# A change to a kernel

A Trainium2 kernel in raw Bass. Each change is traced through the code before it is run; then its result is given, and at the end why.

## The inputs

From the reference program:

~~~python
kernel_name = 'mk_seq_postln_d1_jaxref_r8_49c300'
~~~

The reference program's inputs, by name, type and shape:

~~~text
L0_attn_x: float32 [32, 256, 128]
L0_attn_wq: float32 [128, 128]
L0_attn_wk: float32 [128, 128]
L0_attn_wv: float32 [128, 128]
L0_attn_wo: float32 [128, 128]
L0_attn_bo: float32 [128]
L0_ffn_w1_w: float32 [512, 128]
L0_ffn_w1_s: float32 [512]
L0_ffn_w2_w: float32 [512, 128]
L0_ffn_w2_s: float32 [512]
L0_ffn_h1_w: float32 [512, 512]
L0_ffn_h1_s: float32 [512]
L0_ffn_h2_w: float32 [512, 512]
L0_ffn_h2_s: float32 [512]
L0_ffn_w3_w: float32 [128, 512]
L0_ffn_w3_s: float32 [128]
~~~

## The kernel

This version passes the check below. Parts that the changes do not touch are left out, as marked.

~~~python
from contextlib import ExitStack
import numpy as np
import concourse.bass as bass
from concourse import mybir
F32 = mybir.dt.float32
F32R = mybir.dt.float32r
BF16 = mybir.dt.bfloat16
ACT = mybir.ActivationFunctionType
ALU = mybir.AluOpType
AX_X = mybir.AxisListType.X
AX_XY = mybir.AxisListType.XY
P = 128
BATCH = 32
SEQ = 256
D = 128
HEADS = 16
DH = D // HEADS
BLK = SEQ // P
HALF = HEADS // 2
GROUP = 4
VCOLS = 32
HID = 512
KT = HID // P
CHUNK = 512
CB = CHUNK // P
CHUNKS = BATCH * SEQ // CHUNK
EPS = 1e-5
RAW_BUFS = 4
N_PIECES = 11
DMA = 16
PARTS = 3
MPARTS = 2
TERMS = 6
STACK = TERMS * DH
GROUPS = 2
TILE = P // GROUPS
HG = HEADS // GROUPS
HH = HG // 2
KA = STACK + 4
MROW = KA
KB = KA + MPARTS
OCOLS = VCOLS // 2
SLOTS = BLK * HEADS
SPILLS = 5
XT_BUFS = 6
def slopes():
    start = 2.0 ** (-2.0 ** (-(np.log2(HEADS) - 3)))
    return [float(np.float32(start * start ** i)) for i in range(HEADS)]
def wait(eng, sem, value):
    if not isinstance(value, int) or value > 0:
        eng.wait_ge(sem, value)
def wait_apart(eng, sem, value, passed):
    wait(eng, sem, value)
    if not isinstance(value, int):
        eng.sem_inc(passed, 1)
AT = {"v": 2, "wo": 2, "pv 3": 4, "max 0": 6, "turn o": 6, "pv 0": 6, "turn norm": 9, "pv 1": 9, "qk": 12, "max 1": 12, "pv 2": 15}
AHEAD = 4
STACKS = 4
A_USES = [use for k in range(HEADS) for use in (k, *(n for n in ("wo", "turn o") if AT[n] == k))]
B_USES = [use for k in range(HEADS) for use in (k, *(n for n in ("v", "max 0", "turn norm", "qk", "max 1") if AT[n] == k))]
A_BANKS, B_BANKS = 3, 4
def packed(h):
    j, g = divmod(h, GROUP)
    return j // 2 * HALF + g * 2 + j % 2
def a_slot(t, k):
    n = k + AHEAD
    return t + 1 + n // HEADS, n % HEADS
def live(index, count):
    return not isinstance(index, int) or 0 <= index < count
def a_bank(t, use):
    return (t * len(A_USES) + A_USES.index(use)) % A_BANKS
def b_bank(t, use):
    return (t * len(B_USES) + B_USES.index(use)) % B_BANKS
def a_batch(t, use):
    return t - {"wo": 2, "turn o": 1}[use] if isinstance(use, str) else a_slot(t, use)[0]
def b_batch(t, use):
    return t + {"v": 0, "max 0": 1, "max 1": 1, "turn norm": -1, "qk": 4}[use] if isinstance(use, str) else t
def last_use(t, use, uses, banks, batch, first):
    at = t * len(uses) + uses.index(use) - banks
    while at >= first * len(uses):
        t, n = divmod(at, len(uses))
        if live(batch(t, uses[n]), BATCH):
            return t, uses[n]
        at -= banks
    return None
def drive(eng, step, first, loop_from, loop_to, last, unroll):
    for t in range(first, loop_from):
        step(t, t % unroll)
    with eng.Fori(0, (loop_to - loop_from) // unroll, 1) as i:
        for u in range(unroll):
            step(i * unroll + (loop_from + u), (loop_from + u) % unroll)
    for t in range(loop_to, last + 1):
        step(t, t % unroll)
class Carried:
    def __init__(self, nc, ctx):
        def sb(name, shape, dt=F32):
            return ctx.enter_context(nc.sbuf_tensor(name, shape, dt))
        def sem(name):
            return ctx.enter_context(nc.semaphore(name))
        self.id_sb = sb("id_sb", [P, P])
        self.minus_half = sb("minus_half", [P, CB])
        self.x_in = sb("x_in", [P, CB, D])
        self.x_parts = sb("x_parts", [P, 2, CHUNK], F32R)
        self.sc = sb("sc", [P, 4, KT])
        self.sc3 = sb("sc3", [P, 1])
        self.lo_max = sb("lo_max", [P, N_PIECES])
        self.has_lo = sb("has_lo", [P, N_PIECES])
        self.flag = sb("flag", [1, 1])
        self.res = [sb(f"res{i}", [P, BLK, D]) for i in range(2)]
        self.meanvar = [sb(f"meanvar{i}", [P, BLK, 2]) for i in range(2)]
        self.vareps = sb("vareps", [P, BLK])
        self.rstd = sb("rstd", [P, BLK])
        self.x1_sb = [sb(f"x1_sb{i}", [P, BLK, D]) for i in range(2)]
# ... lines 114 to 116 left out
        self.ps_a = [ctx.enter_context(nc.psum_tensor(f"ps_a{i}", [P, 512], F32)) for i in range(A_BANKS)]
        self.ps_b = [ctx.enter_context(nc.psum_tensor(f"ps_b{i}", [P, 512], F32)) for i in range(B_BANKS)]
        self.ps_o = ctx.enter_context(nc.psum_tensor("ps_o", [P, 512], F32))
        self.sem = sem
        self.xin_landed, self.scales_landed = sem("xin_landed"), sem("scales_landed")
        self.xT_done, self.x_hi, self.x_lo = sem("xT_done"), sem("x_hi"), sem("x_lo")
        self.flag_set, self.stats_done = sem("flag_set"), sem("stats_done")
        self.eps_done, self.rstd_done = sem("eps_done"), sem("rstd_done")
        self.x1_done, self.x1_stored = sem("x1_done"), sem("x1_stored")
# ... lines 126 to 138 left out
def load_chunk(sp, x1_dram, c, dst, signal):
    for n in range(CHUNK // SEQ):
        sp.dma_start(dst[:, n * BLK:(n + 1) * BLK, :],
                     x1_dram.rearrange("(c n) p a d -> c p n a d", n=CHUNK // SEQ)[c, :, n, :, :]).then_inc(signal, DMA)
class Tail:
    pass
def attention(nc, block, wts, x, xT, wqT, wkT, wvT, woT, bo, qscale, ident, eye, corner, rows, x1_dram, qk_dram, raw_w, scales,
              carried):
    slope = slopes()
    with ExitStack() as ctx:
        def sb(name, shape, dt=F32):
            return ctx.enter_context(nc.sbuf_tensor(name, shape, dt))
# ... lines 151 to 154 left out
        stats_done, x1_done, x1_stored = carried.stats_done, carried.x1_done, carried.x1_stored
# ... lines 156 to 172 left out
        xb_sb = [sb(f"xb_sb{i}", [P, BLK, D]) for i in range(2)]
        neg_sb = sb("neg_sb", [P, 2, P])
        negmax = neg_sb[:, :, 0:BLK * HALF].rearrange("p n (g h a) -> p n g h a", g=GROUPS, h=HH)
        max_f = [sb(f"max_f{i}", [BLK * HALF, P]) for i in range(2)]
        mrow = [sb(f"mrow{i}", [BLK * HALF, MPARTS, P], BF16) for i in range(2)]
        o_sb = sb("o_sb", [P, 2, SEQ])
        recip = sb("recip", [P, SLOTS])
        o_norm = sb("o_norm", [P, BLK, D])
        oT_sb = sb("oT_sb", [P, SEQ])
        bn6 = sb("bn6", [P, BLK, 6])
        ones = sb("ones", [P, VCOLS])
        raw = sb("raw", [P, RAW_BUFS, HID])
        ps_a, ps_b = carried.ps_a, carried.ps_b
        ps_o = carried.ps_o[:].rearrange("p (n t) -> p n t", n=2)
        tail = Tail()
        qk_const_landed = sem("qk_const_landed")
        const_landed, late_landed = sem("const_landed"), sem("late_landed")
        const_set, wq_scaled = sem("const_set"), sem("wq_scaled")
        rows_landed = sem("rows_landed")
        rows_laid = [sem(f"rows_laid{i}") for i in range(STACKS)]
        v_laid = sem("v_laid")
        xT_landed, x_landed = sem("xT_landed"), sem("x_landed")
        qk_done, qk_copied, qk_first, qk_left = sem("qk_done"), sem("qk_copied"), sem("qk_first"), sem("qk_left")
        qk_second, qk_split = sem("qk_second"), sem("qk_split")
        spilled = sem("spilled")
        stacked = [[sem(f"stacked{i}_{half}") for half in range(2)] for i in range(2)]
        v_done, v_copied = sem("v_done"), sem("v_copied")
        scores_a, max_done = sem("scores_a"), sem("max_done")
        mT_done, m_copied, m_first, m_split = sem("mT_done"), sem("m_copied"), sem("m_first"), sem("m_split")
        m_landed = [sem(f"m_landed{i}") for i in range(2)]
        scores_b, exp_done = sem("scores_b"), sem("exp_done")
        pv_done, o_copied = sem("pv_done"), sem("o_copied")
        o_turned, recip_done, normed = sem("o_turned"), sem("recip_done"), sem("normed")
        oT_done, oT_copied = sem("oT_done"), sem("oT_copied")
        wo_done, res_done = sem("wo_done"), sem("res_done")
        bn_done, xb_done = sem("bn_done"), sem("xb_done")
        neg_set = sem("neg_set")
        ones_set, lo_marked, lo_counted = sem("ones_set"), sem("lo_marked"), sem("lo_counted")
        raw_landed, raw_split = [sem(f"raw_landed{i}") for i in range(RAW_BUFS)], sem("raw_split")
        raw_hi, lo_seen = sem("raw_hi"), sem("lo_seen")
        FIRST, LAST = -4, BATCH + 1
        X_BANK = next(i for i in range(A_BANKS) if all(
            a_bank(t, use) != i for t, use in ((BATCH, "wo"), (BATCH, "turn o"), (BATCH + 1, "wo"))))
        pieces = []
        for (hi, lo), src in zip(wts, raw_w):
            kt, n = src.shape[1:]
            for a in range(0, kt, HID // n):
                pieces.append(tuple(w[:, a:a + HID // n, :] for w in (hi, lo, src)))
        PIECE_FIRST = 2
        piece_at = range(PIECE_FIRST, PIECE_FIRST + N_PIECES)
        assert len(pieces) == N_PIECES
        def raw_piece(n):
            width = pieces[n][2].shape[2]
            return raw[:, n % RAW_BUFS, :].rearrange("p (k n) -> p k n", n=width)
        N_CONST, N_QK_CONST, N_LATE = 3, 3, 3
        FLAG_AT = PIECE_FIRST + N_PIECES + 2
        tail.o_copied, tail.exp_done, tail.oT_copied, tail.normed, tail.res_done = o_copied, exp_done, oT_copied, normed, res_done
        tail.ps_s, tail.ps_x, tail.ps_y = (carried.ps_o, ps_a[X_BANK]), ps_a[a_bank(BATCH, "turn o")], ps_a[a_bank(BATCH + 1, "wo")]
        last_norm = b_bank(BATCH, "turn norm")
        tail.ps_r = [ps_b[(last_norm + 1 + o) % B_BANKS] for o in range(KT)]
        @block.sync
        def _(sp):
            sp.dma_start(xT_sb[0][:], xT[0]).then_inc(xT_landed, DMA)
            sp.dma_start(wk_sb[:], wkT).then_inc(qk_const_landed, DMA)
            sp.dma_start(rows_sb, rows).then_inc(rows_landed, DMA)
            def spill(b, par):
                parts, terms = qk_sb[par], qk_dram[par].rearrange("n r d h t -> n (d h) r t")
                wait(sp, qk_first, b + 1)
                sp.dma_start(terms[1, :, 0:3, :],
                             parts[:, 0, 1, :].unsqueeze(1).broadcast_to([P, 3, SEQ])).then_inc(spilled, DMA)
                wait(sp, qk_second, b + 1)
                sp.dma_start(terms[1, :, 3:5, :],
                             parts[:, 1, 1, :].unsqueeze(1).broadcast_to([P, 2, SEQ])).then_inc(spilled, DMA)
                sp.dma_start(terms[0, :, 3:5, :], parts[:, 0:2, 0, :]).then_inc(spilled, DMA)
                wait(sp, qk_split, b + 1)
                sp.dma_start(terms[0, :, 0:3, :], parts[:, 0:3, 0, :]).then_inc(spilled, DMA)
                sp.dma_start(terms[:, :, 5, :].rearrange("n p t -> p n t"),
                             parts.rearrange("p r n t -> p (r n) t")[:, 0:6:5, :]).then_inc(spilled, DMA)
            def stack(b, half):
                src = qk_dram[b % 2].rearrange("n r d (g h j) t -> h g (r d) n (j t)", g=GROUPS, h=2)
                for g in range(GROUPS):
                    dst = qk_stack[b % STACKS][g * TILE:g * TILE + STACK, :, half * HH:(half + 1) * HH, :]
                    sp.dma_start(dst.rearrange("p n j t -> p n (j t)"), src[half, g]).then_inc(stacked[b % 2][half], DMA)
            def max_rows(b, i, hf):
                wait(sp, m_split, b * 2 + hf + 1)
                for r in range(MPARTS):
                    dst = qk_stack[i][MROW + r:P:TILE, 0, hf * HH:(hf + 1) * HH, :]
                    sp.dma_start(dst.rearrange("g h (b q) -> g (h b) q", b=BLK),
                                 mrow[hf][:, r, :]).then_inc(m_landed[hf], DMA)
            def step(t, s):
# ... lines 263 to 270 left out
                    sp.dma_start(xT_sb[(t + 5) % XT_BUFS][:], xT[t + 5]).then_inc(xT_landed, DMA)
                if live(t - 3, BATCH):
                    wait(sp, x1_done, t - 2)
                    wait(sp, x1_stored, (t - 3) * DMA)
                    sp.dma_start(x1_dram[t - 3], x1_sb[1 - par][:]).then_inc(x1_stored, DMA)
                if live(t, BATCH):
                    wait(sp, xb_done, t - 1)
                    wait(sp, x_landed, t * DMA)
                    sp.dma_start(x_sb[par][:], x[t].rearrange("(a p) d -> p a d", p=P)).then_inc(x_landed, DMA)
                if t == -1:
                    max_rows(0, 0, 0)
                if live(t + 3, BATCH):
                    for half in range(2):
                        wait(sp, stacked[1 - par][half], (t + 3) // 2 * GROUPS * DMA)
                    spill(t + 3, 1 - par)
                if live(t + 1, BATCH) and t >= 0:
                    max_rows(t + 1, (s + 1) % STACKS, 0)
                if live(t + 3, BATCH):
                    wait(sp, spilled, (t + 4) * SPILLS * DMA)
                    wait(sp, scores_b, t * HEADS)
                    if t + 3 < STACKS:
                        sp.wait_ge(rows_laid[t + 3], 2)
                    stack(t + 3, 0)
                    if t + 3 == 0:
                        stack(0, 1)
                if t == BATCH - 1:
                    for i in range(4):
                        sp.dma_start(carried.sc[:, i, :], scales[i]).then_inc(carried.scales_landed, DMA)
                    sp.dma_start(carried.sc3[:], scales[4]).then_inc(carried.scales_landed, DMA)
                    load_chunk(sp, x1_dram, 0, carried.x_in, carried.xin_landed)
                if t == BATCH:
                    sp.wait_ge(carried.xT_done, 1)
                    load_chunk(sp, x1_dram, 1, carried.x_in, carried.xin_landed)
            for t in range(FIRST, LAST + 1):
                step(t, t % STACKS)
                if t == FIRST + 1:
                    for dst, src in ((wv_sb, wvT), (wo_sb, woT), (bo_sb, bo)):
                        sp.dma_start(dst[:], src).then_inc(late_landed, DMA)
        @block.tensor
        def _(pe):
            def take_a(t, use):
                before = last_use(t, use, A_USES, A_BANKS, a_batch, FIRST)
                if before is not None:
                    b = a_batch(*before)
                    if before[1] == "wo":
                        wait(pe, res_done, b + 1)
                    elif before[1] == "turn o":
                        wait(pe, normed, b + 1)
                    else:
                        wait(pe, max_done, b * HEADS + a_slot(*before)[1] + 1)
                return ps_a[a_bank(t, use)]
            def take_b(t, use):
                before = last_use(t, use, B_USES, B_BANKS, b_batch, FIRST)
                if before is not None:
                    b = b_batch(*before)
                    if before[1] == "v":
                        wait(pe, v_copied, b + 1)
                    elif before[1] == "turn norm":
                        wait(pe, oT_copied, b + 1)
                    elif before[1] == "qk":
                        wait(pe, qk_copied, b + 1)
                    elif isinstance(before[1], str):
                        wait(pe, m_copied, b * 2 + int(before[1][-1]) + 1)
                    else:
                        wait(pe, exp_done, b * HEADS + before[1] + 1)
                return ps_b[b_bank(t, use)]
            def score_max(ps, i, h, qb, side):
                g, j = h % GROUPS, h // GROUPS
                rows_of, at = slice(g * TILE, g * TILE + KA), qb * P + side * TILE
                pe.matmul(ps[side * TILE:(side + 1) * TILE, qb * SEQ:(qb + 1) * SEQ], q_stack[i][rows_of, j, at:at + TILE],
                          k_stack[i][rows_of, j, :], start=(qb == 0), stop=False, skip_group_check=True)
            def score_exp(ps, i, k, kb, side):
                h = k ^ 1
                g, j = h % GROUPS, h // GROUPS
                rows_of, at = slice(g * TILE, g * TILE + KB), kb * P + side * TILE
                pe.matmul(ps[side * TILE:(side + 1) * TILE, kb * SEQ:(kb + 1) * SEQ], k_stack[i][rows_of, j, at:at + TILE],
                          q_stack[i][rows_of, j, :], start=(kb == 0), stop=False, skip_group_check=True)
            def add_corner(ps, g, turned, sub):
                rows_of, side = slice(g * TILE, (g + 1) * TILE), slice(sub * TILE, (sub + 1) * TILE)
                out = ps[side, :].rearrange("p (b c) -> p b c", c=P)[:, 0:4:3, side]
                return pe.matmul(out, eye_sb[rows_of, :], corner_sb[rows_of, 2 * turned + sub, :, :], start=False,
                                 stop=True, skip_group_check=True)
            def scores(t, s, k):
                b_a, h_a = a_slot(t, k)
                i_a = (s + (1 if k < HEADS - AHEAD else 2)) % STACKS
                in_a, in_b = live(b_a, BATCH), live(t, BATCH)
                if in_a:
                    if h_a % HALF == 0:
                        wait(pe, stacked[b_a % 2][h_a // HALF], (b_a // 2 + 1) * GROUPS * DMA)
                    to_a = take_a(t, k)
                if in_b:
                    if k % HALF == 0:
                        wait(pe, m_landed[k // HALF], (t + 1) * MPARTS * DMA)
                    to_b = take_b(t, k)
                for half in range(BLK):
                    for side in range(2):
                        if in_a:
                            score_max(to_a, i_a, h_a, half, side)
                        if in_b:
                            score_exp(to_b, s, k, half, side)
                for sub in range(2):
                    if in_a:
                        mm_a = add_corner(to_a, h_a % GROUPS, 0, sub)
                    if in_b:
                        mm_b = add_corner(to_b, (k ^ 1) % GROUPS, 1, sub)
                if in_a:
                    mm_a.then_inc(scores_a, 1)
                if in_b:
                    mm_b.then_inc(scores_b, 1)
            def pv(b, par, j):
                if j == 0:
                    wait(pe, v_copied, b + 1)
# ... lines 383 to 395 left out
            def turn_max(t, hf):
                wait(pe, max_done, (t + 1) * HEADS + (hf + 1) * HALF)
                ps = take_b(t, f"max {hf}")
                if t < 0:
                    pe.wait_ge(neg_set, 1)
                pe.transpose(ps[:, 0:P], neg_sb[:, hf, :], id_sb[:]).then_inc(mT_done, 1)
            def project_v(t):
                wait(pe, xT_landed, (t + 1) * DMA)
                ps = take_b(t, "v")
                for tb in range(BLK):
                    mm = pe.matmul(ps[:, tb * D:(tb + 1) * D], xT_sb[t % XT_BUFS][:, tb * P:(tb + 1) * P],
                                   wv_sb[:], start=True, stop=True, skip_group_check=True)
                mm.then_inc(v_done, 1)
            def project_out(t):
                wait(pe, oT_copied, t - 1)
                ps = take_a(t, "wo")
                for qb in range(BLK):
                    mm = pe.matmul(ps[:, qb * D:(qb + 1) * D], oT_sb[:, qb * P:(qb + 1) * P], wo_sb[:],
                                   start=True, stop=True, skip_group_check=True)
                mm.then_inc(wo_done, 1)
                if t == FLAG_AT:
                    pe.wait_ge(ones_set, 1)
                    pe.wait_ge(lo_marked, 1)
                    pe.matmul(ps[0:VCOLS, SEQ:SEQ + N_PIECES], ones[:], has_lo[:], start=True, stop=True,
                              skip_group_check=True).then_inc(lo_counted, 1)
            def turn_o(t):
                wait(pe, o_copied, t)
                ps = take_a(t, "turn o")
                for qb in range(BLK):
                    for j in range(2):
                        mm = pe.transpose(ps[:, (qb * 2 + j) * P:(qb * 2 + j + 1) * P],
                                          o_sb[:, j, qb * P:(qb + 1) * P], id_sb[:])
                mm.then_inc(o_turned, 1)
            def turn_norm(t):
                wait(pe, normed, t)
                ps = take_b(t, "turn norm")
                for qb in range(BLK):
                    mm = pe.transpose(ps[:, qb * P:(qb + 1) * P], o_norm[:, qb, :], id_sb[:])
                mm.then_inc(oT_done, 1)
            def project_qk(t):
                wait(pe, xT_landed, (t + 5) * DMA)
                if t == FIRST:
                    pe.wait_ge(wq_scaled, 1)
                ps = take_b(t, "qk")
                for n, w in enumerate((wqs_sb, wk_sb)):
                    mm = pe.matmul(ps[:, n * SEQ:(n + 1) * SEQ], w[:], xT_sb[(t + 4) % XT_BUFS][:], start=True, stop=True,
                                   skip_group_check=True)
                mm.then_inc(qk_done, 1)
            def step(t, s):
                par = s % 2
                if t == FIRST + 2:
                    pe.wait_ge(const_landed, N_CONST * DMA)
                    pe.wait_ge(const_set, 2)
                if t == 0:
                    pe.wait_ge(late_landed, N_LATE * DMA)
                if t == BATCH:
                    pe.wait_ge(carried.xin_landed, CHUNK // SEQ * DMA)
                    pe.wait_ge(max_done, BATCH * HEADS)
                    for a in range(CB):
                        mm = pe.transpose(ps_a[X_BANK][:, a * P:(a + 1) * P], carried.x_in[:, a, :], id_sb[:])
                    mm.then_inc(carried.xT_done, 1)
                for k in range(HEADS):
                    scores(t, s, k)
                    if k == AT["v"] and live(t, BATCH):
                        project_v(t)
                    if k == AT["wo"] and live(t - 2, BATCH):
                        project_out(t)
                    if k == (3 if t < 0 else AT["max 0"]) and live(t + 1, BATCH):
                        turn_max(t, 0)
                    if k == AT["turn o"] and live(t - 1, BATCH - 1):
                        turn_o(t)
                    if k == AT["turn norm"] and live(t - 1, BATCH - 1):
                        turn_norm(t)
                    if k == AT["qk"] and live(t + 4, BATCH):
                        project_qk(t)
                    if k == AT["max 1"] and live(t + 1, BATCH):
                        turn_max(t, 1)
                    if k == AT["pv 3"] and live(t - 1, BATCH):
                        pv(t - 1, 1 - par, 3)
                    for j in range(3):
                        if k == AT[f"pv {j}"] and live(t, BATCH):
                            pv(t, par, j)
            for t in range(FIRST, BATCH + 1):
                step(t, t % STACKS)
            tail.turn_o, tail.turn_norm, tail.project_out = turn_o, turn_norm, project_out
        @block.scalar
        def _(act):
            def copy_max(t, hf):
                wait(act, mT_done, (t + 1) * 2 + hf + 1)
                wait(act, m_split, t * 2 + hf + 1)
                nc.scalar.activation(max_f[hf][:], ps_b[b_bank(t, f"max {hf}")][0:BLK * HALF, 0:P],
                                     ACT.Copy).then_inc(m_copied, 1)
            def copy_oT(t):
                wait(act, oT_done, t)
                wait(act, wo_done, t - 1)
                nc.scalar.activation(oT_sb[:], ps_b[b_bank(t, "turn norm")][:, 0:SEQ], ACT.Copy).then_inc(oT_copied, 1)
            def lay_rows(i, n):
                nc.scalar.activation(qk_stack[i][:, n, :, :], rows_sb[:, n, :].unsqueeze(1).broadcast_to([P, HG, SEQ]),
                                     ACT.Copy).then_inc(rows_laid[i], 1)
            def step(t, s):
                par = s % 2
                if t == BATCH:
                    act.wait_ge(carried.xT_done, 1)
                    nc.scalar.activation(carried.x_parts[:, 0, :], ps_a[X_BANK][:], ACT.Copy).then_inc(carried.x_hi, 1)
                for k in range(HEADS):
                    if live(t, BATCH):
                        h = k ^ 1
                        wait(act, scores_b, t * HEADS + k + 1)
                        if k % GROUP == 0:
                            wait(act, pv_done, t * 4 + k // GROUP - 1)
                        nc.scalar.activation(probs[:, h % HALF, :], ps_b[b_bank(t, k)][:], ACT.Exp,
                                             scale=slope[h]).then_inc(exp_done, 1)
                    if k == 2 and live(t, BATCH):
                        wait(act, v_done, t + 1)
                        wait(act, pv_done, (t - 1) * 4)
                        if t < 2:
                            act.wait_ge(v_laid, 4)
                        nc.scalar.activation(v_aug[par][:, :, :, 0:DH],
                                             ps_b[b_bank(t, "v")][:, 0:BLK * D].rearrange("p (a h d) -> p a h d", a=BLK, d=DH),
                                             ACT.Copy).then_inc(v_copied, 1)
                    if k == 3 and live(t - 1, BATCH):
                        wait(act, pv_done, t * 4)
                        wait(act, o_turned, t - 1)
                        nc.scalar.activation(o_sb[:], ps_o[:], ACT.Copy).then_inc(o_copied, 1)
                    if k == 6 and live(t + 1, BATCH):
                        copy_max(t, 0)
                    if k == 9 and live(t - 1, BATCH - 1):
                        copy_oT(t)
                    if k == 12 and live(t + 4, BATCH):
                        wait(act, qk_done, t + 5)
                        wait(act, qk_left, t + 4)
                        nc.scalar.activation(qk_f[:], ps_b[b_bank(t, "qk")][:].rearrange("p (n t) -> p n t", n=2),
                                             ACT.Copy).then_inc(qk_copied, 1)
                    if k == 12 and live(t + 1, BATCH):
                        copy_max(t, 1)
                    if t < FIRST + 3 and k == 12:
                        act.wait_ge(rows_landed, DMA)
                        lay_rows(t - FIRST, 1)
                        if t == FIRST + 2:
                            for i, n in ((2, 0), (3, 0), (3, 1)):
                                lay_rows(i, n)
            for dst, src in ((wq_sb, wqT), (qscale_sb, qscale)):
                act.dma_start(dst[:], src).then_inc(qk_const_landed, DMA)
            for dst, src in ((eye_f, eye), (corner_f, corner), (id_sb, ident)):
                act.dma_start(dst[:], src).then_inc(const_landed, DMA)
            for t in range(FIRST, BATCH + 1):
                step(t, t % STACKS)
            tail.copy_oT = copy_oT
        @block.vector
        def _(dve):
            def lay_rows(i):
                nc.vector.tensor_copy(qk_stack[i][:, 0, :, :], rows_sb[:, 0, :].unsqueeze(1).broadcast_to([P, HG, SEQ])
                                      ).then_inc(rows_laid[i], 1)
            def lay_constants():
                dve.wait_ge(const_landed, N_CONST * DMA)
                nc.vector.tensor_copy(eye_sb[:], eye_f[:]).then_inc(const_set, 1)
                nc.vector.tensor_copy(corner_sb[:], corner_f[:].unsqueeze(2).broadcast_to([P, 4, BLK, TILE])).then_inc(const_set, 1)
            def add_residual(t, par):
                wait(dve, wo_done, t - 1)
                wait(dve, xb_done, t - 1)
                wait(dve, x1_done, t - 3)
                nc.vector.tensor_tensor(res[par][:].rearrange("p a d -> p (a d)"), ps_a[a_bank(t, "wo")][:, 0:BLK * D],
                                        xb_sb[par][:].rearrange("p a d -> p (a d)"), ALU.add).then_inc(res_done, 1)
            def take_stats(t, par):
                wait(dve, res_done, t - 1)
                for a in range(BLK):
                    nc.vector.bn_stats(bn6[:, a, :], res[par][:, a, :]).then_inc(bn_done, 1)
            def sum_stats(t, par):
                wait(dve, bn_done, (t - 1) * BLK)
                for a in range(BLK):
                    nc.vector.bn_aggr(meanvar[par][:, a, :], bn6[:, a, :]).then_inc(stats_done, 1)
            def split_first():
                parts = qk_sb[0]
                dve.wait_ge(qk_copied, 1)
                nc.vector.tensor_copy(parts[:, 0, :, :], qk_f[:]).then_inc(qk_first, 1)
                dve.wait_ge(qk_first, 1)
                nc.vector.tensor_tensor(qk_rest[:], qk_f[:], parts[:, 0, :, :], ALU.subtract).then_inc(qk_left, 1)
                dve.wait_ge(qk_left, 1)
                nc.vector.tensor_copy(parts[:, 1, :, :], qk_rest[:]).then_inc(qk_second, 1)
                dve.wait_ge(qk_second, 1)
                nc.vector.tensor_tensor(parts[:, 2, :, :], qk_rest[:], parts[:, 1, :, :], ALU.subtract).then_inc(qk_split, 1)
            def normalise(t):
                b = t - 1
                packs = ps_a[a_bank(t, "turn o")][:].rearrange("p (i c) -> p i c", c=OCOLS)
                wait(dve, o_turned, b + 1)
                nc.vector.reciprocal(recip[:], packs[:, :, DH]).then_inc(recip_done, 1)
                wait(dve, oT_done, b)
                wait(dve, recip_done, b + 1)
                nc.vector.tensor_tensor(o_norm[:].rearrange("p a (h d) -> p (a h) d", d=DH), packs[:, :, 0:DH],
                                        recip[:].unsqueeze(2).broadcast_to([P, SLOTS, DH]),
                                        ALU.mult).then_inc(normed, 1)
            def step(t, s):
                par = s % 2
                if t == BATCH:
                    dve.wait_ge(carried.x_hi, 1)
                    nc.vector.tensor_tensor(carried.x_parts[:, 1, :], ps_a[X_BANK][:], carried.x_parts[:, 0, :].bitcast(F32),
                                            ALU.subtract).then_inc(carried.x_lo, 1)
                for k in range(HEADS):
                    b_a, h_a = a_slot(t, k)
                    if live(b_a, BATCH):
                        if h_a % HALF == 0:
                            wait(dve, mT_done, b_a * 2 + h_a // HALF - 1)
                        wait(dve, scores_a, b_a * HEADS + h_a + 1)
                        nc.vector.tensor_reduce(negmax[:, h_a // HALF, h_a % GROUPS, h_a % HALF // GROUPS, :],
                                                ps_a[a_bank(t, k)][:].rearrange("p (b k) -> p b k", b=BLK),
                                                AX_X, ALU.max, negate=True).then_inc(max_done, 1)
                    if k == 2 and live(t - 2, BATCH):
                        if t == FLAG_AT:
                            dve.wait_ge(lo_counted, 1)
                            nc.vector.tensor_reduce(carried.flag[:], ps_a[a_bank(t, "wo")][0:1, SEQ:SEQ + N_PIECES], AX_X,
                                                    ALU.max).then_inc(carried.flag_set, 1)
                        add_residual(t, par)
                    if k == 4 and live(t - 2, BATCH):
                        take_stats(t, par)
                    if k == 5 and live(t - 2, BATCH):
                        sum_stats(t, par)
                    if k == 6 and live(t - 1, BATCH):
                        normalise(t)
                    if t == FLAG_AT - 1 and k == 12:
                        dve.wait_ge(lo_seen, N_PIECES)
                        nc.vector.tensor_scalar(has_lo[:], lo_max[:], 0.0, None, ALU.not_equal).then_inc(lo_marked, 1)
                    if t - 1 in piece_at and k == 12:
                        n = t - 1 - PIECE_FIRST
                        dve.wait_ge(raw_split, n + 1)
                        nc.vector.tensor_reduce(lo_max[:, n:n + 1], pieces[n][1].bitcast(F32), AX_XY, ALU.max,
                                                apply_absolute_value=True).then_inc(lo_seen, 1)
            dve.wait_ge(qk_const_landed, N_QK_CONST * DMA)
            nc.vector.tensor_tensor(wqs_sb[:], wq_sb[:], qscale_sb[:], ALU.mult).then_inc(wq_scaled, 1)
            split_first()
            dve.wait_ge(rows_landed, DMA)
            lay_rows(0)
            lay_constants()
            lay_rows(1)
            for t in range(FIRST, BATCH + 1):
                step(t, t % STACKS)
            tail.add_residual, tail.take_stats, tail.sum_stats = add_residual, take_stats, sum_stats
        @block.gpsimd
        def _(pool):
            for i in range(2):
                nc.gpsimd.memset(v_aug[i][:, :, :, DH + 1:VCOLS], 0.0).then_inc(v_laid, 1)
                nc.gpsimd.memset(v_aug[i][:, :, :, DH:DH + 1], 1.0).then_inc(v_laid, 1)
            nc.gpsimd.memset(carried.minus_half[:], -0.5).then_inc(carried.eps_done, 1)
            nc.gpsimd.memset(ones[:], 1.0).then_inc(ones_set, 1)
            nc.gpsimd.memset(neg_sb[:, :, BLK * HALF:P], 0.0).then_inc(neg_set, 1)
            bo_b = bo_sb[:].unsqueeze(1).broadcast_to([P, BLK, D])
            def load_piece(n):
                if n >= RAW_BUFS:
                    pool.wait_ge(raw_split, n - RAW_BUFS + 1)
                nc.gpsimd.dma_start(raw_piece(n), pieces[n][2]).then_inc(raw_landed[n % RAW_BUFS], DMA)
            def split_piece(n):
                hi, lo, _ = pieces[n]
                pool.wait_ge(raw_landed[n % RAW_BUFS], (n // RAW_BUFS + 1) * DMA)
                nc.gpsimd.tensor_copy(hi, raw_piece(n)).then_inc(raw_hi, 1)
                pool.wait_ge(raw_hi, n + 1)
                nc.gpsimd.tensor_tensor(lo, raw_piece(n), hi.bitcast(F32), ALU.subtract).then_inc(raw_split, 1)
            def split_max(b, hf):
                wait(pool, m_copied, b * 2 + hf + 1)
                wait(pool, m_landed[hf], b * MPARTS * DMA)
                nc.gpsimd.tensor_copy(mrow[hf][:, 0, :], max_f[hf][:]).then_inc(m_first, 1)
                wait(pool, m_first, b * 2 + hf + 1)
                nc.gpsimd.tensor_tensor(mrow[hf][:, 1, :], max_f[hf][:], mrow[hf][:, 0, :], ALU.subtract).then_inc(m_split, 1)
            def split_qk(b, parts):
                wait(pool, qk_copied, b + 1)
                wait(pool, qk_split, b)
                wait(pool, spilled, (b - 1) * SPILLS * DMA)
                nc.gpsimd.tensor_copy(parts[:, 0, :, :], qk_f[:]).then_inc(qk_first, 1)
                wait(pool, qk_first, b + 1)
                nc.gpsimd.tensor_tensor(qk_rest[:], qk_f[:], parts[:, 0, :, :], ALU.subtract).then_inc(qk_left, 1)
                wait(pool, qk_left, b + 1)
                nc.gpsimd.tensor_copy(parts[:, 1, :, :], qk_rest[:]).then_inc(qk_second, 1)
                wait(pool, qk_second, b + 1)
                nc.gpsimd.tensor_tensor(parts[:, 2, :, :], qk_rest[:], parts[:, 1, :, :], ALU.subtract).then_inc(qk_split, 1)
            def step(t, s):
                par = s % 2
                if t + 1 in piece_at:
                    load_piece(t + 1 - PIECE_FIRST)
                if live(t, BATCH):
                    split_max(t, 1)
                if t == -1:
                    split_max(0, 0)
                if live(t + 3, BATCH) and t + 3 > 0:
                    split_qk(t + 3, qk_sb[1 - par])
                if live(t + 1, BATCH) and t >= 0:
                    split_max(t + 1, 0)
                if live(t - 1, BATCH):
                    if t == 1:
                        pool.wait_ge(late_landed, N_LATE * DMA)
                    wait(pool, x_landed, t * DMA)
                    wait(pool, res_done, t - 3)
                    nc.gpsimd.tensor_tensor(xb_sb[1 - par][:], x_sb[1 - par][:], bo_b, ALU.add).then_inc(xb_done, 1)
                if live(t - 2, BATCH - 1):
                    norm_x1(nc, pool, t - 2, par, carried)
                if t in piece_at:
                    split_piece(t - PIECE_FIRST)
            for t in range(FIRST, LAST + 1):
                step(t, t % STACKS)
    return tail
def ffn(nc, block, wts, x1_dram, out, carried, tail):
    (w1h, w1l), (w2h, w2l), (h1h, h1l), (h2h, h2l), (w3h, w3l) = wts
    with ExitStack() as ctx:
        def sb(name, shape, dt=F32):
            return ctx.enter_context(nc.sbuf_tensor(name, shape, dt))
# ... lines 698 to 700 left out
        xin_landed, xT_done, x_hi, x_lo = carried.xin_landed, carried.xT_done, carried.x_hi, carried.x_lo
# ... lines 702 to 719 left out
        l4_done, y_copied, y_turned = sem("l4_done"), sem("y_copied"), sem("y_turned")
        res_done, bn_done, stats_done = sem("res2_done"), sem("bn2_done"), sem("stats2_done")
        eps_done, rstd_done, out_done = sem("eps2_done"), sem("rstd2_done"), sem("out_done")
        STEPS = dict(first=-1, loop_from=3, loop_to=CHUNKS - 3, last=CHUNKS, unroll=1)
        def tokens(dram, c):
            return dram[c].rearrange("a p d -> p a d")
        out_c = out.rearrange("(c n) (a p) d -> c p n a d", n=CHUNK // SEQ, p=P)
        NB = CHUNK // SEQ
        @block.sync
        def _(sp):
            def step(c, s):
                if live(c - 1, CHUNKS):
                    wait_apart(sp, res_done, c - 1, passed["sp"])
                    load_chunk(sp, x1_dram, c - 1, x_res, xres_landed)
                if live(c - 2, CHUNKS):
                    wait_apart(sp, out_done, c - 1, passed["sp"])
                    for n in range(NB):
                        sp.dma_start(out_c[c - 2, :, n, :, :], y_out[:, n * BLK:(n + 1) * BLK, :]).then_inc(out_stored, DMA)
                if live(c + 3, CHUNKS):
                    wait_apart(sp, xT_done, c + 3, passed["sp"])
                    load_chunk(sp, x1_dram, c + 3, x_in, xin_landed)
                if isinstance(c, int) and c == 0:
                    sp.wait_ge(carried.x1_done, BATCH)
                    sp.dma_start(x1_dram[BATCH - 1], carried.x1_sb[(BATCH - 1) % 2][:]).then_inc(carried.x1_stored, DMA)
                if isinstance(c, int) and c == 1:
                    sp.wait_ge(carried.x1_stored, BATCH * DMA)
            drive(sp, step, **STEPS)
            sp.wait_ge(out_done, CHUNKS)
            for n in range(NB):
                sp.dma_start(out_c[CHUNKS - 1, :, n, :, :], y_out[:, n * BLK:(n + 1) * BLK, :]).then_inc(out_stored, DMA)
            sp.wait_ge(out_stored, CHUNKS * NB * DMA)
        @block.tensor
        def _(pe):
            def product_part(ps, o, wh, wl, ah, al, kt, k):
                w_hi = wh[:, k, o * P:(o + 1) * P]
                a_hi, a_lo = (ah[:, k, :], al[:, k, :]) if kt > 1 else (ah, al)
                pe.matmul(ps[:], w_hi, a_hi, start=(k == 0), stop=False)
                if wl is not None:
                    pe.matmul(ps[:], wl[:, k, o * P:(o + 1) * P], a_hi, start=False, stop=False)
                return pe.matmul(ps[:], w_hi, a_lo, start=False, stop=(k == kt - 1))
            def product(ps, o, wh, wl, ah, al, kt, ready=None):
                for k in range(kt):
                    if ready is not None:
                        ready(k)
                    mm = product_part(ps, o, wh, wl, ah, al, kt, k)
                return mm
            def step(c, s, lows):
                if isinstance(c, int) and c == 0:
# ... lines 768 to 779 left out
                if live(c - 1, CHUNKS):
                    if isinstance(c, int) and c == 1:
                        pe.wait_ge(tail.res_done, BATCH)
                    wait(pe, res_done, c - 1)
                    product(ps_y, 0, w3h, lows["w3"], g3h, g3l, KT,
                            lambda k: wait(pe, g3_lo, (c - 1) * KT + k + 1)).then_inc(l4_done, 1)
                if live(c + 1, CHUNKS):
# ... lines 787 to 791 left out
                    for o in range(KT):
# ... lines 793 to 803 left out
                        if first and o == 2:
                            tail.project_out(BATCH + 1)
                if live(c + 2, CHUNKS):
                    wait(pe, xin_landed, (c + 3) * NB * DMA)
# ... lines 808 to 834 left out
        def _(act):
            def gelus(c, layer, in_done, out_hi, prev_use, prev_lo, done):
                for o in range(KT):
                    wait(act, in_done, c * KT + o + 1)
                    wait(act, prev_lo[0], prev_lo[1] + o + 1)
                    if o == 0 and prev_use is not None:
                        wait(act, *prev_use)
                    if layer == 0 and o == 0 and isinstance(c, int) and c == 0:
                        act.wait_ge(carried.stats_done, BATCH * BLK)
                    scale = sc[:, 2 + layer, o:o + 1]
                    nc.scalar.activation(gelu_f[:, o, :], ps_r[o][:], ACT.Gelu, scale=scale)
                    nc.scalar.activation(out_hi[:, o, :], ps_r[o][:], ACT.Gelu, scale=scale).then_inc(done, 1)
            def step(c, s):
                if live(c, CHUNKS):
                    gelus(c, 0, l2_done, g2h, (l3_done, c * KT), (g3_lo, (c - 1) * KT), gelu2_done)
                for o in range(KT):
                    if live(c + 1, CHUNKS):
                        wait(act, silu_in, (c + 1) * KT + o + 1)
                        wait(act, gate_done, c * KT + o + 1)
                        nc.scalar.activation(act_f[:, o, :], ps_s[o % 2][:], ACT.Silu,
                                             scale=sc[:, 0, o:o + 1]).then_inc(silu_done, 1)
                    if o == 1 and isinstance(c, int) and c == -1:
                        tail.copy_oT(BATCH)
                    if o == 1 and live(c - 1, CHUNKS):
                        wait(act, l4_done, c)
                        wait(act, y_turned, c - 1)
                        nc.scalar.activation(y_sb[:], ps_y[:], ACT.Copy, scale=sc3[:, 0:1]).then_inc(y_copied, 1)
                if isinstance(c, int) and c == -1:
                    for o in range(KT):
                        act.wait_ge(gate_done, o + 1)
                        nc.scalar.activation(g1h[:, o, :], gate_f[:, o, :], ACT.Copy).then_inc(g1_hi, 1)
                if live(c + 2, CHUNKS):
                    wait(act, xT_done, c + 3)
                    wait(act, up_in, (c + 2) * KT)
                    nc.scalar.activation(xh, ps_x[:], ACT.Copy).then_inc(x_hi, 1)
                if live(c, CHUNKS):
                    gelus(c, 1, l3_done, g3h, (l4_done, c), (g2_lo, c * KT), gelu3_done)
            act.wait_ge(carried.scales_landed, 5 * DMA)
            drive(act, step, **STEPS)
        @block.vector
        def _(dve):
            def lows(c, hi, lo, done, signal):
                for o in range(KT):
                    wait(dve, done, c * KT + o + 1)
                    nc.vector.tensor_tensor(lo[:, o, :], gelu_f[:, o, :], hi[:, o, :].bitcast(F32),
                                            ALU.subtract).then_inc(signal, 1)
            def normalise(c):
                wait(dve, rstd_done, c + 1)
                wait(dve, out_stored, c * NB * DMA)
                wait_apart(dve, stats_done, (c + 1) * CB, passed["dve"])
                for a in range(CB):
                    ins = nc.vector.tensor_scalar(y_out[:, a, :], res[:, a, :], meanvar[:, a, 0:1],
                                                  rstd[:, a:a + 1], ALU.subtract, ALU.mult)
                ins.then_inc(out_done, 1)
            def step(c, s):
# ... lines 890 to 893 left out
                if live(c + 1, CHUNKS):
# ... lines 895 to 904 left out
                    for i in range(KT + 1):
                        n = (c + 1) * KT + i
                        if i < KT and not first:
                            wait(dve, gate_done, n + 1)
                            nc.vector.tensor_copy(g1h[:, i, :], gate_f[:, i, :]).then_inc(g1_hi, 1)
# ... lines 910 to 921 left out
                if live(c - 1, CHUNKS):
# ... lines 923 to 925 left out
                    nc.vector.tensor_tensor(res[:].rearrange("p a d -> p (a d)"), ps_y[:],
                                            x_res[:].rearrange("p a d -> p (a d)"), ALU.add).then_inc(res_done, 1)
                if live(c, CHUNKS):
                    lows(c, g3h, g3l, gelu3_done, g3_lo)
                if live(c - 1, CHUNKS):
                    wait(dve, res_done, c)
                    for a in range(CB):
                        nc.vector.bn_stats(bn6[:, a, :], res[:, a, :]).then_inc(bn_done, 1)
# ... lines 934 to 940 left out
        def _(pool):
            norm_x1(nc, pool, BATCH - 1, (BATCH - 1) % 2, carried)
            def step(c, s):
                if live(c - 1, CHUNKS):
                    wait(pool, out_done, c - 1)
                    wait_apart(pool, stats_done, c * CB, passed["pool"])
                    nc.gpsimd.tensor_scalar(vareps[:], meanvar[:, :, 1], EPS, None, ALU.add).then_inc(eps_done, 1)
                    wait(pool, eps_done, c)
                    nc.gpsimd.tensor_tensor(rstd[:], vareps[:], minus_half[:], ALU.pow).then_inc(rstd_done, 1)
            drive(pool, step, **STEPS)
def build(nc, a, out):
    x1_dram = nc.dram_tensor("x1_scratch", [BATCH, P, BLK, D], F32, kind="Internal").ap()
    qk_dram = nc.dram_tensor("qk_scratch", [2, 2, TERMS, DH, HEADS, SEQ], BF16, kind="Internal").ap()
    with ExitStack() as ctx:
        wts = []
        for name, kt, n in (("w1", 1, HID), ("w2", 1, HID), ("h1", KT, HID), ("h2", KT, HID), ("w3", KT, D)):
            wts.append(tuple(ctx.enter_context(nc.sbuf_tensor(f"{name}_{part}", [P, kt, n], F32R)) for part in ("hi", "lo")))
# ... lines 958 to 964 left out
def bias_rows():
# ... lines 966 to 973 left out
    for g in range(GROUPS):
        for r, (query, key) in enumerate(pairs):
            rows[g * TILE + STACK + r, 0], rows[g * TILE + STACK + r, 1] = query, key
        rows[g * TILE + MROW:g * TILE + KB, 1] = 1.0
    return rows
def shape_constants():
    i = np.arange(TILE, dtype=np.float32)
# ... lines 981 to 984 left out
    qscale = np.tile(1.0 / (np.array(slopes()).reshape(HG, GROUPS).T.reshape(-1) * np.sqrt(float(DH))), DH).astype(np.float32)
    return {
        "qscale": np.broadcast_to(qscale, (P, D)),
        "ident": np.eye(P, dtype=np.float32),
        "eye": np.tile(np.eye(TILE, dtype=np.float32), (GROUPS, 1)),
# ... lines 990 to 992 left out
def by_slot(w):
    order = sorted(range(HEADS), key=packed)
    return w.T.reshape(D, HEADS, DH)[:, order].reshape(D, D)
def by_feature(w):
    return w.reshape(HG, GROUPS, DH, D).transpose(2, 1, 0, 3).reshape(D, D).T
def kernel(**inputs):
    import concourse.bacc as bacc
# ... lines 1000 to 1012 left out
    for name, value in laid.items():
        value = np.ascontiguousarray(value)
        arrays[f"in_{name}"] = value
        operands[name] = nc.dram_tensor(f"in_{name}", value.shape, mybir.dt.from_np(value.dtype), kind="ExternalInput").ap()
    out = nc.dram_tensor("out_0", (BATCH, SEQ, D), F32, kind="ExternalOutput").ap()
    build(nc, operands, out)
    r = run_bass_kernel_spmd(nc, [arrays], core_ids=[0])
    return r.results[0]["out_0"]
~~~

## The check

Each version is built for the chip and then run in the instruction-level simulator with its race detector on. The run must end, and the outputs must be finite and agree with the reference within bounds. A version can fail by a data race, a semaphore race, a deadlock, NaN or inf, wrong values, a read of memory that it has not written, or a refusal by the build. The simulator fills memory that was never written with NaN and refuses most reads of bytes that still belong to an earlier tile.

## Change 1, to the kernel above

~~~diff
--- before.py
+++ after.py
@@ -53,7 +53,7 @@
     wait(eng, sem, value)
     if not isinstance(value, int):
         eng.sem_inc(passed, 1)
-AT = {"v": 2, "wo": 2, "pv 3": 4, "max 0": 6, "turn o": 6, "pv 0": 6, "turn norm": 9, "pv 1": 9, "qk": 12, "max 1": 12, "pv 2": 15}
+AT = {"v": 1, "wo": 1, "pv 3": 4, "max 0": 6, "turn o": 6, "pv 0": 6, "turn norm": 8, "pv 1": 10, "qk": 13, "max 1": 13, "pv 2": 15}
 AHEAD = 4
 STACKS = 4
 A_USES = [use for k in range(HEADS) for use in (k, *(n for n in ("wo", "turn o") if AT[n] == k))]
@@ -68,7 +68,11 @@
 def live(index, count):
     return not isinstance(index, int) or 0 <= index < count
 def a_bank(t, use):
+    if (t, use) == (BATCH + 1, "wo"):
+        return next(i for i in range(A_BANKS) if i not in (a_bank(BATCH, "turn o"), spare_bank()))
     return (t * len(A_USES) + A_USES.index(use)) % A_BANKS
+def spare_bank():
+    return next(i for i in range(A_BANKS) if i not in (a_bank(BATCH, "wo"), a_bank(BATCH, "turn o")))
 def b_bank(t, use):
     return (t * len(B_USES) + B_USES.index(use)) % B_BANKS
 def a_batch(t, use):
@@ -211,8 +215,7 @@
         raw_landed, raw_split = [sem(f"raw_landed{i}") for i in range(RAW_BUFS)], sem("raw_split")
         raw_hi, lo_seen = sem("raw_hi"), sem("lo_seen")
         FIRST, LAST = -4, BATCH + 1
-        X_BANK = next(i for i in range(A_BANKS) if all(
-            a_bank(t, use) != i for t, use in ((BATCH, "wo"), (BATCH, "turn o"), (BATCH + 1, "wo"))))
+        X_BANK = spare_bank()
         pieces = []
         for (hi, lo), src in zip(wts, raw_w):
             kt, n = src.shape[1:]
@@ -309,6 +312,9 @@
         @block.tensor
         def _(pe):
             def take_a(t, use):
+                if (t, use) == (BATCH + 1, "wo"):
+                    wait(pe, res_done, BATCH - 1)
+                    return ps_a[a_bank(t, use)]
                 before = last_use(t, use, A_USES, A_BANKS, a_batch, FIRST)
                 if before is not None:
                     b = a_batch(*before)
@@ -456,10 +462,10 @@
                     mm.then_inc(carried.xT_done, 1)
                 for k in range(HEADS):
                     scores(t, s, k)
+                    if k == AT["wo"] and live(t - 2, BATCH):
+                        project_out(t)
                     if k == AT["v"] and live(t, BATCH):
                         project_v(t)
-                    if k == AT["wo"] and live(t - 2, BATCH):
-                        project_out(t)
                     if k == (3 if t < 0 else AT["max 0"]) and live(t + 1, BATCH):
                         turn_max(t, 0)
                     if k == AT["turn o"] and live(t - 1, BATCH - 1):
@@ -517,18 +523,18 @@
                         wait(act, pv_done, t * 4)
                         wait(act, o_turned, t - 1)
                         nc.scalar.activation(o_sb[:], ps_o[:], ACT.Copy).then_inc(o_copied, 1)
-                    if k == 6 and live(t + 1, BATCH):
+                    if k == 3 and live(t + 1, BATCH):
                         copy_max(t, 0)
                     if k == 9 and live(t - 1, BATCH - 1):
                         copy_oT(t)
-                    if k == 12 and live(t + 4, BATCH):
+                    if k == 13 and live(t + 4, BATCH):
                         wait(act, qk_done, t + 5)
                         wait(act, qk_left, t + 4)
                         nc.scalar.activation(qk_f[:], ps_b[b_bank(t, "qk")][:].rearrange("p (n t) -> p n t", n=2),
                                              ACT.Copy).then_inc(qk_copied, 1)
-                    if k == 12 and live(t + 1, BATCH):
+                    if k == 14 and live(t + 1, BATCH):
                         copy_max(t, 1)
-                    if t < FIRST + 3 and k == 12:
+                    if t < FIRST + 3 and k == 14:
                         act.wait_ge(rows_landed, DMA)
                         lay_rows(t - FIRST, 1)
                         if t == FIRST + 2:
@@ -599,7 +605,7 @@
                         nc.vector.tensor_reduce(negmax[:, h_a // HALF, h_a % GROUPS, h_a % HALF // GROUPS, :],
                                                 ps_a[a_bank(t, k)][:].rearrange("p (b k) -> p b k", b=BLK),
                                                 AX_X, ALU.max, negate=True).then_inc(max_done, 1)
-                    if k == 2 and live(t - 2, BATCH):
+                    if k == 1 and live(t - 2, BATCH):
                         if t == FLAG_AT:
                             dve.wait_ge(lo_counted, 1)
                             nc.vector.tensor_reduce(carried.flag[:], ps_a[a_bank(t, "wo")][0:1, SEQ:SEQ + N_PIECES], AX_X,
@@ -607,7 +613,7 @@
                         add_residual(t, par)
                     if k == 4 and live(t - 2, BATCH):
                         take_stats(t, par)
-                    if k == 5 and live(t - 2, BATCH):
+                    if k == 11 and live(t - 2, BATCH):
                         sum_stats(t, par)
                     if k == 6 and live(t - 1, BATCH):
                         normalise(t)
~~~

### Trace

1. Hunks in order.
- `AT`: v, wo 2→1; turn norm 9→8; pv 1 9→10; qk, max 1 12→13. This reorders `A_USES` and `B_USES`, hence the `ps_a` and `ps_b` banks.
- `a_bank` special case for (33, "wo"), plus `spare_bank`.
- `X_BANK = spare_bank()`.
- `take_a(33, "wo")` waits `res_done` 31 directly.
- PE step: `project_out` before `project_v`.
- ACT: `copy_max(t, 0)` k 6→3; qk copy 12→13; `copy_max(t, 1)` and `lay_rows` 12→14.
- DVE: residual and flag k 2→1; `sum_stats` 5→11.

2. New A order: 0,1,wo,2,3,4,5,6,turn o,7..15, 18 uses. Since 18%3=0, bank = index%3: wo index 2 → bank 2; turn o index 8 → bank 2; head slot 15 index 17 → bank 2. New B order: 0,1,v,2,3,4,5,6,max 0,7,8,turn norm,9,10,11,12,13,qk,max 1,14,15, 21 uses over 4 banks. PE program order at one k is project_out, project_v, turn_max, turn_o, turn_norm, project_qk, turn_max 1; this agrees with the list orders within each family.

3. Special banks. `spare_bank()` excludes 2 and 2, giving 0. `a_bank(33,"wo")` excludes 2 and 0, giving 1. So `ps_s[1]` is bank 0, `ps_x` bank 2, `ps_y` bank 1: distinct. The calls inside use t=32, so there is no endless recursion.

4. Is bank 0 free for the x transposes at t=32? `a_slot(31,k)` is already batch 32 or more, so the A scores end at t=30, k=11. wo and turn o of steps 31 and 32 sit in bank 2. PE waits `max_done` 512 before the transposes, which covers every reduce of bank 0. Closed.

5. Is bank 1 free for `project_out(33)`? Only scores used it, and the same `max_done` 512 wait already ran on PE. The `res_done` 31 wait is met by `add_residual(32)` in the DVE loop. `add_residual(33)` reads `a_bank(33,"wo")`, the same bank 1. PE then waits `tail.res_done` 32 before `product(ps_y...)`. Closed.

6. Does `turn_o(32)` in the tail find bank 2 free? `last_use` goes index 8 → 5 (dead) → 2, wo of t=32, live as batch 30: wait `res_done` 31. Correct. The tail's call site of `turn_o` is left out; `ps_s[1]`, `ps_x` and `ps_y` stay distinct.

7. Main suspicion: ACT at k=3 waits `mT_done` 2t+3, but PE signals it at k=6. Can PE reach k=6 without ACT passing k=3? For t≥0: scores 4 (index 5) needs index 1, exp 1. Scores 5 (index 6) needs v, `v_copied` from ACT k=2. Scores 6 (index 7) needs index 3, slot 2, exp. max 0 (index 8) needs index 4, slot 3; its exp is issued before `copy_max` within ACT k=3. `turn_max` also wants `max_done` (t+1)*16+8, the DVE reduce at k=3. PE's pv 3 at k=4 works on batch t-1, whose exps are past; ACT's o_sb copy waits on it and sits before `copy_max`. pv 0 follows `turn_max`. No cycle, by a margin of zero slots.

8. DVE's part of that path: k=1 residual waits `wo_done` t-1 (PE k=1), `xb_done` t-1 and `x1_done` t-3 (Pool steps t-1 and t-2). At k=4, h_a=8 waits `mT_done` 2t+2, given by the previous step's max 1. None needs ACT beyond k=3.

9. `copy_max(t,0)` also waits `m_split` 2t+1, Pool's `split_max(t,0)` in step t-1. PE's scores(t,0) already waits `m_landed[0]` for that batch, so it adds nothing. The first trip t=-1: PE turns at k=3 after `max_done` 8; ACT's `m_split` value is -1 and skipped. The bank is (-13)%4=3, previous live use qk of t=-2, `qk_copied` waited.

10. Rest of B. Slot 7 (index 9) needs slot 4 exp; slot 8 slot 5; turn norm (11) slot 6; slot 9 (12) max 0, `m_copied`; 10→7; 11→8; 12→turn norm, `oT_copied` t. ACT copies oT at k=9, after exp 9, which needs only scores 9. Slot 13→9; qk (17)→10; max 1 (18)→11; 14→12; 15→13. The next step's slot 0 needs `qk_copied`, slot 1 needs `m_copied` from ACT k=14. ACT's order qk then max 1 matches PE's. All are backward.

11. Turn norm at PE k=8 needs `normed` t. DVE's normalise is at k=6 after `o_turned`, issued by PE at k=6. PE scores 7 and 8 need slots 5 and 6 reduced (indices 9→6 and 10→7), both before normalise on DVE. ACT's `o_copied` comes before its `copy_max` wait. Closes.

12. pv 1 moves to k=10. ACT exp at k=12 waits `pv_done` 4t+2; PE slots up to 10 need exp 7, and group 1 itself ends at slot 7. The inner lines of pv are left out, but its group completes at exp 7.

13. v earlier: index 2 needs the previous step's index 19, slot 14. ACT copies v at k=2 under `v_done`. project_out needs `oT_copied` t-1, made in step t-1, and its bank 2 needs slot 15 of t-1, `max_done` waited. PE's next bank 2 use, slot 4, waits `res_done` t-1. At FLAG_AT=15 the flag matmul uses columns 256..266 of bank 2, and DVE waits `lo_counted` before reading, then issues the residual whose `res_done` frees the bank; VectorE's queue is strict FIFO (the Trainium skill, "PSUM"). `lo_marked` comes from step 14, k=12.

14. `sum_stats` at k=11: bn6 is written at k=4 and next at k=4 of t+1, where `take_stats` first waits for the `res_done` of `add_residual(t+1)`, issued on DVE after this `bn_aggr`; the `bn_done` wait remains. Does Pool stall in a cycle? Pool's `norm_x1(t-2)` comes after both split_max and split_qk in step t, so PE's slot 8 of t has its `m_split`. Pool's next work feeds step t+1. DVE k=12 waits `raw_split` of Pool step t-1, which needs only DVE t-1, k=11. SP waits `x1_done` t-2, again step t-1. At t=32 the k loop still reaches 11.

15. Start: `lay_rows(t-FIRST,1)` at k=14 follows the qk copy of k=13. At t=-4 that copy waits `qk_done` 1 and no `qk_left`; split_first then runs on DVE. SP's `rows_laid` waits for stacks 0..3 are met in ACT steps -4..-2. Later `qk_left` t+4 is Pool's split of batch t+3 in step t, needing `spilled` up to batch t+1, an earlier SP step. No cycle.

16. `ps_r`: `b_bank(32,"turn norm")` = 683%4 = 3, so `ps_r` is banks 0,1,2,3 with the norm bank last, the same relation as the list defines. `turn_norm(32)` chains 679, 675 dead, 671 = slot 15 of t=31: `exp_done` 512. The ffn waits on first use are left out; 512 exps cover the score uses of all four banks.

17. Weighing: the riskiest change is `copy_max` at k=3 against PE's k=6, closed by max 0's bank predecessor being slot 3. The next is bank 1 for the final wo, closed by `pe.wait_ge(max_done, BATCH * HEADS)`. No fault was found in the printed lines; the residue is the left-out ffn start. The forecast is a pass.

Verdict before the run: it passes the check (chance of passing: 88 in 100).

### Result

The version passed the check. It also gave the right result on a Trainium2 chip.

## Why change 1 passed

A near version failed with a data race:

~~~text
PsumBankConflict: PSUM bank conflict (core 0): DVE READ(ps_a2) and the earlier PE WRITE(ps_a2) both use PSUM bank 2, partitions 0-31, and nothing orders them: the earlier instruction is PE instruction #7641 and engine DVE is only synchronized with PE instructions through #7637.
Prior Instruction I-14968 :  PE Matmult out=[dt.float32@ps_a2_set+384:[[512, 128], [1, 128]]] in=[dt.float32@id_sb_set:[[128, 128], [1, 128]], dt.float32@x_in_set+384:[[512, 128], [1, 128]]] start_tensor_calc=True stop_tensor_calc=True is_transpose=True tile_size=(128, 128) tile_position=(0, 0)  update:S[xT_done]++1
[cut]
~~~

From that version to this one:

~~~diff
--- before.py
+++ after.py
@@ -69,5 +69,9 @@
     return not isinstance(index, int) or 0 <= index < count
 def a_bank(t, use):
+    if (t, use) == (BATCH + 1, "wo"):
+        return next(i for i in range(A_BANKS) if i not in (a_bank(BATCH, "turn o"), spare_bank()))
     return (t * len(A_USES) + A_USES.index(use)) % A_BANKS
+def spare_bank():
+    return next(i for i in range(A_BANKS) if i not in (a_bank(BATCH, "wo"), a_bank(BATCH, "turn o")))
 def b_bank(t, use):
     return (t * len(B_USES) + B_USES.index(use)) % B_BANKS
@@ -212,6 +216,5 @@
         raw_hi, lo_seen = sem("raw_hi"), sem("lo_seen")
         FIRST, LAST = -4, BATCH + 1
-        X_BANK = next(i for i in range(A_BANKS) if all(
-            a_bank(t, use) != i for t, use in ((BATCH, "wo"), (BATCH, "turn o"), (BATCH + 1, "wo"))))
+        X_BANK = spare_bank()
         pieces = []
         for (hi, lo), src in zip(wts, raw_w):
@@ -310,4 +313,7 @@
         def _(pe):
             def take_a(t, use):
+                if (t, use) == (BATCH + 1, "wo"):
+                    wait(pe, res_done, BATCH - 1)
+                    return ps_a[a_bank(t, use)]
                 before = last_use(t, use, A_USES, A_BANKS, a_batch, FIRST)
                 if before is not None:
~~~

The riskiest place is the handover of the `ps_a` banks to the tail. The new `AT` puts `wo` at index 2 and `turn o` at index 8 of 18 `A_USES`. With `A_BANKS` 3, the plain formula gives bank 2 for (32, wo), (32, turn o) and (33, wo). `tail.ps_x` and `tail.ps_y` would then both be bank 2.

The near version had exactly that. Its named PE instruction is a transpose of `x_in` into `ps_a2` that increments `xT_done`. The DVE read is likely `add_residual(33)`, whose only wait on PE's work is for `wo_done`; its other waits are `xb_done` and `x1_done`. DVE is synchronized through #7637 and the transpose is #7641, which fits the fourth of the four transposes of `x_in`. The message does not name the reading instruction.

The rule comes from the message and from the Trainium skill, "PSUM": two engines on one bank and quadrant need an order, whatever the address.

The special case in `a_bank` moves (33, wo) to bank 1, leaving bank 2 to `ps_x` and bank 0 to `ps_s[1]`. Earlier scores in bank 1 are closed by `pe.wait_ge(max_done, BATCH * HEADS)`; `take_a` waits `res_done` 31. Before the change `wo` was index 3, so the banks were 0 for `wo`, 2 for `turn o` and 1 for `X_BANK`, which protected the same lines.

The trace in hindsight. The forecast was right. Step 3 decided it by finding banks 0, 2 and 1 distinct, with steps 4 and 5 closing their earlier users. It did not spell out that without the special case `ps_x` and `ps_y` coincide in bank 2.

Step 15 is false in "SP's `rows_laid` waits for stacks 0..3 are met in ACT steps -4..-2": for stacks 0 and 1 ACT gives one increment each, and the second comes from DVE's `lay_rows(0)` and `lay_rows(1)`.

Steps 6 and 16 rested partly on left-out ffn lines, and step 12 on the left-out body of `pv`. The pass settles the doubt about the ffn start for the simulator, and the chip run gave the right result.

To carry over. When a change reorders a rotating PSUM bank list, recompute the bank of every buffer later handed over by that formula, and check that buffers live together but guarded by different semaphores do not land in one bank.
